# Gated complex sequence mixing with a top-2 mixture-of-experts feed-forward

A Trainium2 kernel in raw Bass, and a series of changes to it. Each change is traced through the code, then its result is given.

The `dispatch` block walks 32 token tiles in four groups of eight. It normalises tokens, makes the router logits, mixes the sequence, and scatters weighted rows into per-expert regions of `rows_dram`, while expert weights are split into a high and a low half in `ew`. The `experts` block then runs 71 row tiles in nine turns: transpose, two up products, Silu, down product and an indirect store. A tail over eight chunks adds the two expert results of each token to `xn`, applies Silu, multiplies by half of `gated` and adds `x`. Each engine runs its own in-order stream, and within a block dependencies between engines are explicit semaphore counts.

## The inputs

The reference program's inputs, by name, type and shape:

~~~text
L0_attn_x: float32 [16, 256, 128]
L0_attn_W_re0: float32 [128, 64]
L0_attn_b_re0: float32 [64]
L0_attn_W_im0: float32 [128, 64]
L0_attn_b_im0: float32 [64]
L0_attn_W_re1: float32 [128, 64]
L0_attn_b_re1: float32 [64]
L0_attn_W_im1: float32 [128, 64]
L0_attn_b_im1: float32 [64]
L0_attn_W_gate: float32 [128, 128]
L0_attn_b_gate: float32 [128]
L0_ffn_Wg: float32 [128, 8]
L0_ffn_bg: float32 [8]
L0_ffn_W1: float32 [8, 128, 512]
L0_ffn_W2: float32 [8, 512, 128]
L0_ffn_W3: float32 [8, 128, 512]
~~~

## The kernel

This version passes the check below. Parts that the changes do not touch are left out, as marked.

~~~python
from contextlib import ExitStack
import numpy as np
import concourse.bass as bass
import concourse.mybir as mybir
F32 = mybir.dt.float32
F32R = mybir.dt.float32r
BF16 = mybir.dt.bfloat16
I32 = mybir.dt.int32
U32 = mybir.dt.uint32
ALU = mybir.AluOpType
ACT = mybir.ActivationFunctionType
X = mybir.AxisListType.X
P = 128
B, S, D = 16, 256, 128
TOK = B * S
NT = TOK // P
E, K, HID = 8, 2, 512
NC = HID // P
SC = 2
DP = D // SC
UW = 2 * SC * DP
GT = 8
NG = NT // GT
GB = GT // 2
HT4 = GT // 2
ROW = D + 1
REG = TOK + P
IDLE = E * REG
J = K * TOK // P + E - 1
TURN = 8
TURNS = -(-J // TURN)
LAST = J - (TURNS - 1) * TURN
CT = 4
CHUNKS = NT // CT
PART = NT // (TURNS - 1)
EC = 3 * NC
EW = EC * P
DUMP = K * TOK
EPS = 1e-5
LOWEST = -3.0e38
R_VALS = np.linspace(0.999, 0.9, SC)
TH_VALS = np.linspace(0.01, 1.0, SC)
# ... lines 43 to 54 left out
def build(nc, x, w_re0, b_re0, w_im0, b_im0, w_re1, b_re1, w_im1, b_im1, w_gate, b_gate,
          w_g, b_g, w1, w2, w3, mix, mix_sums, out):
    rows_dram = nc.dram_tensor("rows_dram", (IDLE + P, ROW), F32).ap()
    y_dram = nc.dram_tensor("y_dram", (K * TOK, D), F32).ap()
    xn_dram = nc.dram_tensor("xn_dram", (TOK, D), F32).ap()
# ... lines 60 to 64 left out
    with ctx:
        def keep(name, shape, dt):
            return ctx.enter_context(nc.sbuf_tensor(name, shape, dt))
        def sem(name):
            return ctx.enter_context(nc.semaphore(name))
# ... lines 70 to 73 left out
        banks = [ctx.enter_context(nc.psum_tensor(f"bank{i}", [P, 512], F32)) for i in range(8)]
# ... lines 75 to 79 left out
def dispatch(nc, sem, banks, ident, ew, gated, plan, rows_dram, xn_tiles, x_tiles,
             w_proj, b_proj, w_gate, b_gate, w_g, b_g, w1, w2, w3, mix, mix_sums):
    ctx = ExitStack()
    with ctx:
        def sb(name, shape, dt):
            return ctx.enter_context(nc.sbuf_tensor(name, shape, dt))
        PW = UW + E
# ... lines 87 to 156 left out
        PAIRS = (2, 3, 0, 1)
# ... lines 158 to 187 left out
        FIRST = 2
        N_CONSTS = 8
        block = ctx.enter_context(nc.Block())
        @block.sync
        def _(sp):
            def tokens(q):
                if q > 1:
                    sp.wait_ge(xn_done, (q - 1) * GT)
                sp.dma_start(x_in_sb[:, q % 2], x_tiles[:, q * GT:(q + 1) * GT, :]).then_inc(x_in[q % 2], 16)
            def weights(e):
                j = e % 2
                if e >= FIRST + 2:
                    sp.wait_ge(w_lo_done, e - 1 - FIRST)
                elif e >= 2:
                    sp.wait_ge(w_lo_first, e - 1)
                for m, w in enumerate((w1, w3)):
                    sp.dma_start(ew_raw[:, j, m * HID:(m + 1) * HID], w[e]).then_inc(w_in[j], 16)
                sp.dma_start(ew_raw[:, j, 2 * HID:EW].rearrange("p (c d) -> p c d", c=NC),
                             w2[e].rearrange("(c p) d -> p c d", p=P)).then_inc(w_in[j], 16)
            tokens(0)
            sp.dma_start(g_bias[:], b_g.partition_broadcast(P)).then_inc(consts_in, 16)
            tokens(1)
            sp.dma_start(sums, mix_sums).then_inc(consts_in, 16)
            for n, b in enumerate(b_proj):
                sp.dma_start(pbias[n % 2:n % 2 + 1, (n // 2) * DP:(n // 2 + 1) * DP],
                             b.unsqueeze(0)).then_inc(consts_in, 16)
            sp.dma_start(gate_raw, w_gate).then_inc(consts_in, 16)
            sp.dma_start(gbias_raw, b_gate.unsqueeze(1)).then_inc(consts_in, 16)
            weights(0)
            weights(1)
            for q in range(NG):
                sp.wait_ge(xn_done, q * GT + GT)
                sp.dma_start(xn_tiles[:, q * GT:(q + 1) * GT, :], xn[:, q % 2]).then_inc(xn_out[q % 2], 16)
                if q + 2 < NG:
                    tokens(q + 2)
                if q + 1 < NG:
                    weights(2 * q + 2)
                    weights(2 * q + 3)
            sp.wait_ge(filled, 1)
            sp.wait_ge(made, 5)
            sp.dma_start(rows_dram[IDLE:IDLE + P, :], pad_row[:]).then_inc(pad_out, 16)
            sp.wait_ge(planned, 3)
            starts = nc.values_load_multi_w_load_instructions(
                plan[0:1, 2 * J:2 * J + E], engines=[mybir.EngineType.SP], min_val=0, max_val=IDLE - P,
                skip_runtime_bounds_check_because="a count of rows is at most TOK")[1]
            for start in starts:
                sp.dma_start(rows_dram[bass.ds(start, P), :], pad_row[:]).then_inc(pad_out, 16)
            sp.wait_ge(pad_out, 16 * (E + 1))
            for k in range(2):
                sp.wait_ge(xn_out[k], 16 * (NG // 2))
        @block.gpsimd
        def _(pool):
            pool.memset(ones, 1.0).then_inc(filled, 1)
            pool.memset(half_power[:], -0.5).then_inc(filled, 1)
            pool.wait_ge(filled, 2)
            pool.affine_select(out=ident[:], in_=ones, compare_op=ALU.is_equal, fill=0.0, base=0,
                               pattern=[[-1, P]], channel_multiplier=1).then_inc(made, 1)
            def inverse_deviation(q):
                pool.wait_ge(var_done, q + 1)
                if q:
                    pool.wait_ge(xn_done, q * GT)
                pool.tensor_tensor(rstd[:], var_eps[:], half_power[:], ALU.pow).then_inc(rstd_done, 1)
            inverse_deviation(0)
            pool.memset(ones_bf[:], 1.0).then_inc(filled, 1)
            pool.memset(keep_sum[:], 1.0).then_inc(filled, 1)
            pool.memset(mask[:], 0.0).then_inc(filled, 1)
            pool.memset(pad_row[:], 0.0).then_inc(filled, 1)
            pool.iota(first_key[:], [[-1, E]], base=E, channel_multiplier=0,
                      allow_small_or_imprecise_dtypes=True).then_inc(made, 1)
            pool.iota(region[:], [[REG, E]], base=0, channel_multiplier=0,
                      allow_small_or_imprecise_dtypes=True).then_inc(made, 1)
            pool.wait_ge(filled, 6)
            pool.affine_select(out=before[:], in_=ones_bf[:], compare_op=ALU.is_gt, fill=0.0, base=0,
                               pattern=[[1, P]], channel_multiplier=-1).then_inc(made, 1)
            pool.iota(pad_row[:, D:ROW].bitcast(U32), [[0, 1]], base=DUMP, channel_multiplier=1).then_inc(made, 1)
            pool.memset(keep_sum[:, :, 0:1], 0.0).then_inc(made, 1)
            pool.iota(dest[:], [[TOK, K], [1, GT]], base=0, channel_multiplier=NT,
                      allow_small_or_imprecise_dtypes=True).then_inc(made, 1)
            pool.iota(steps[:], [[1, J]], base=0, channel_multiplier=0,
                      allow_small_or_imprecise_dtypes=True).then_inc(made, 1)
            for e in range(FIRST):
                pool.wait_ge(w_hi_done, e + 1)
                pool.tensor_tensor(ew[:, e * EC:(e + 1) * EC, 1], ew_raw[:, e % 2].rearrange("p (c d) -> p c d", c=EC),
                                   ew[:, e * EC:(e + 1) * EC, 0].bitcast(F32), ALU.subtract
                                   ).then_inc(w_lo_first, 1)
            inverse_deviation(1)
            for q in range(NG):
                k = q % 2
                pool.wait_ge(idx_done, q + 1)
                pool.wait_ge(dest_done, q + 1)
                for n in range(K * GT):
                    i, slot = n // K, n % K
                    pool.wait_ge(row_done, q * K * GT + n + 1)
                    at = slot * GT + i
                    pool.indirect_dma_start(
                        out=rows_dram[:, :],
                        out_offset=bass.IndirectOffsetOnAxis(ap=slot_row[:, k, at:at + 1], axis=0),
                        in_=rows[:, k, at, :], in_offset=None).then_inc(sent[k], 16)
                    if n == 2 and q:
                        pool.wait_ge(sent[1 - k], 16 * K * GT * ((q + 1) // 2))
                        pool.sem_inc(groups_sent, 1)
                    if n == K * GT - 3 and q + 2 < NG:
                        inverse_deviation(q + 2)
            for k in range(2):
                pool.wait_ge(sent[k], 16 * K * GT * (NG // 2))
        @block.scalar
        def _(act):
# ... lines 295 to 299 left out
            act.wait_ge(proj_in, 16 * 5)
            act.activation(route_hi_lo[:, 0:E], proj_raw[:, UW:PW], ACT.Copy).then_inc(split_hi, 1)
            act.activation(proj_hi[:], proj_raw[:, 0:UW], ACT.Copy).then_inc(split_hi, 1)
            def weights_hi(e):
                act.wait_ge(w_in[e % 2], (e // 2 + 1) * 48)
                act.activation(ew[:, e * EC:(e + 1) * EC, 0], ew_raw[:, e % 2].rearrange("p (c d) -> p c d", c=EC),
                               ACT.Copy).then_inc(w_hi_done, 1)
            def gate_tanh(q):
                for half in range(2):
                    act.wait_ge(gate_ready, q * 2 + half + 1)
                    if q == 0:
                        act.wait_ge(split_lo, 4)
                    act.activation(tanh_t[:, 2 * q + half], gate_bank[half][:], ACT.Tanh, scale=0.5, bias=gbias[:]
                                   ).then_inc(tanh_done, 1)
            def tokens_hi(q):
                for half in range(2):
                    act.wait_ge(xt_ready, q * 2 + half + 1)
                    act.activation(xt_hi[:, half], xt_bank[half][:], ACT.Copy).then_inc(xt_hi_done, 1)
            def h_out(q, tb):
                act.wait_ge(h_ready, q * 2 + tb + 1)
                if q and tb == 0:
                    act.wait_ge(gated_done, q * 2)
                act.activation(h[:].rearrange("p (b t) d -> p t b d", t=2)[:, tb],
                               h_bank[tb][:].rearrange("p (b d) -> p b d", b=GB), ACT.Copy
                               ).then_inc(h_done, 1)
            def h_hi(q):
                for half in range(2):
                    act.wait_ge(ht_ready, q * 2 + half + 1)
                    act.activation(ht_hi[:, half], ht_bank[half][:], ACT.Copy).then_inc(ht_hi_done, 1)
            def projection_hi(q, first, end):
                for n in range(first, end):
                    act.wait_ge(u_ready, q * (GT // 2) + n + 1)
                    p = PAIRS[n]
                    act.activation(u_hi[:, 2 * p:2 * p + 2], u_bank[p][:].rearrange("p (i d) -> p i d", i=2),
                                   ACT.Copy).then_inc(u_hi_done, 1)
            def weighted_rows(q, first, end):
                for n in range(first, end):
                    i, slot = n // K, n % K
                    act.activation(rows[:, q % 2, slot * GT + i, 0:D], xn[:, q % 2, i], ACT.Copy,
                                   scale=weight[:, slot, i:i + 1]).then_inc(row_done, 1)
            def setup():
                act.wait_ge(consts_in, 16 * N_CONSTS)
                act.activation(gate_hi[:], gate_raw, ACT.Copy).then_inc(split_hi, 1)
                act.wait_ge(made, 1)
                act.activation(ident_r[:], ident[:], ACT.Copy).then_inc(split_hi, 1)
                act.wait_ge(mix_in, 16)
                act.activation(mix_hi[:], mix_raw, ACT.Copy).then_inc(mix_hi_done, 1)
                act.wait_ge(hb_ready, 1)
                act.activation(h_bias_hi[:].rearrange("p t d -> p (t d)"), h_bank[0][:, 0:2 * D], ACT.Copy
                               ).then_inc(hb_hi_done, 1)
            for q in range(NG):
                tokens_hi(q)
                if q == 0:
                    setup()
                else:
                    weighted_rows(q - 1, 4 if q > 1 else 12, K * GT)
                weights_hi(2 * q)
                weights_hi(2 * q + 1)
                if q:
                    h_out(q - 1, 0)
                else:
                    projection_hi(0, 0, 2)
                act.wait_ge(gap_done, q + 1)
                act.activation(ratio[:], gap[:], ACT.Exp).then_inc(exp_done, 1)
                if q:
                    h_out(q - 1, 1)
                else:
                    projection_hi(0, 2, GT // 2)
                act.wait_ge(weight_done, q * 2 + 2)
                if q > 1:
                    act.wait_ge(groups_sent, q - 1)
                weighted_rows(q, 0, 2 if q else 12)
                if q:
                    h_hi(q - 1)
                    projection_hi(q, 0, 2)
                    weighted_rows(q, 2, 4)
                    gate_tanh(q - 1)
                    projection_hi(q, 2, GT // 2)
            weighted_rows(NG - 1, 4, K * GT)
            for tb in range(2):
                h_out(NG - 1, tb)
            h_hi(NG - 1)
            gate_tanh(NG - 1)
        @block.vector
        def _(dve):
            def statistics(q, first, end):
                if first == 0:
                    dve.wait_ge(x_in[q % 2], q // 2 * 16 + 16)
                for i in range(first, end):
                    dve.bn_stats(stats[:, i], x_in_sb[:, q % 2, i]).then_inc(stats_done, 1)
            def next_statistics(q, i):
                if q + 1 < NG:
                    statistics(q + 1, i, i + 1)
            def deviation(q):
                dve.wait_ge(stats_done, q * GT + GT)
                dve.sem_inc(stats_seen, 1)
                for i in range(GT):
                    dve.bn_aggr(moments[:, i], stats[:, i]).then_inc(moments_done, 1)
            def variance(q):
                dve.wait_ge(moments_done, q * GT + GT)
                dve.tensor_scalar(var_eps[:], moments[:, :, 1], EPS, None, ALU.add).then_inc(var_done, 1)
            def projection_lo(q, n):
                dve.wait_ge(u_hi_done, q * (GT // 2) + n + 1)
                p = PAIRS[n]
                dve.tensor_tensor(u_lo[:, 2 * p:2 * p + 2], u_bank[p][:].rearrange("p (i d) -> p i d", i=2),
                                  u_hi[:, 2 * p:2 * p + 2].bitcast(F32), ALU.subtract).then_inc(u_lo_done, 1)
            def weights_lo(e):
                if e < FIRST:
                    return
                dve.wait_ge(w_hi_done, e + 1)
                dve.tensor_tensor(ew[:, e * EC:(e + 1) * EC, 1], ew_raw[:, e % 2].rearrange("p (c d) -> p c d", c=EC),
                                  ew[:, e * EC:(e + 1) * EC, 0].bitcast(F32), ALU.subtract
                                  ).then_inc(w_lo_done, 1)
            def h_lo(q, half):
                dve.wait_ge(ht_hi_done, q * 2 + half + 1)
                dve.tensor_tensor(ht_lo[:, half], ht_bank[half][:], ht_hi[:, half].bitcast(F32),
                                  ALU.subtract).then_inc(ht_lo_done, 1)
            def gated_half(q, half):
                dve.wait_ge(tanh_ready, q * 2 + half + 1)
                dve.scalar_tensor_tensor(
                    out=gated[:, q * GT + half * HT4:q * GT + (half + 1) * HT4, :].rearrange("p i d -> p (i d)"),
                    in0=gate_bank[half][:], scalar=1.0,
                    in1=h[:, half * HT4:(half + 1) * HT4].rearrange("p i d -> p (i d)"),
                    op0=ALU.add, op1=ALU.mult).then_inc(gated_done, 1)
            chained = [0]
            def chain(ins):
                ins.then_inc(route, 1)
                chained[0] += 1
            def chain_wait():
                dve.wait_ge(route, chained[0])
# ... lines 430 to 432 left out
            for q in range(NG):
# ... lines 434 to 439 left out
                    dve.tensor_scalar(xn[:, k, i], x_in_sb[:, k, i], moments[:, i, 0:1], rstd[:, i:i + 1],
                                      ALU.subtract, ALU.mult).then_inc(xn_done, 1)
                if q == 0:
                    dve.wait_ge(split_hi, 2)
                    dve.tensor_tensor(route_hi_lo[:, E:2 * E], proj_raw[:, UW:PW],
                                      route_hi_lo[:, 0:E].bitcast(F32), ALU.subtract).then_inc(split_lo, 1)
                    dve.tensor_tensor(proj_lo[:], proj_raw[:, 0:UW], proj_hi[:].bitcast(F32), ALU.subtract
                                      ).then_inc(split_lo, 1)
                else:
                    projection_lo(q - 1, 2)
                    if q > 1:
                        gated_half(q - 2, 1)
                for half in range(2):
                    dve.wait_ge(xt_hi_done, q * 2 + half + 1)
                    dve.tensor_tensor(xt_lo[:, half], xt_bank[half][:], xt_hi[:, half].bitcast(F32),
                                      ALU.subtract).then_inc(xt_lo_done, 1)
                if q:
                    projection_lo(q - 1, 3)
                if q > 1:
                    gated_half(q - 2, 0)
                if q == 0:
                    dve.wait_ge(consts_in, 16 * N_CONSTS)
                    dve.tensor_scalar(gbias[:], gbias_raw, 0.5, None, ALU.mult).then_inc(split_lo, 1)
                    dve.wait_ge(split_hi, 3)
                    dve.tensor_tensor(gate_lo[:], gate_raw, gate_hi[:].bitcast(F32), ALU.subtract
                                      ).then_inc(split_lo, 1)
                    dve.wait_ge(mix_hi_done, 1)
                    dve.tensor_tensor(mix_lo[:], mix_raw, mix_hi[:].bitcast(F32), ALU.subtract
                                      ).then_inc(mix_lo_done, 1)
# ... lines 469 to 479 left out
                dve.wait_ge(logits_done, q * 2 + 1)
                dve.tensor_tensor(logits[:], parts[:, 1], logits[:], ALU.add).then_inc(logits_done, 1)
                dve.wait_ge(logits_done, q * 2 + 2)
                for s, l in enumerate((logits, logits2)):
# ... lines 484 to 531 left out
                chain(dve.tensor_tensor(position[:], pos_at.rearrange("p (e i) -> p e i", e=E),
                                        region[:].unsqueeze(2).broadcast_to([P, E, GT]), ALU.add))
                chain_wait()
                dve.tensor_scalar(dest[:], dest[:], float(GT), None, ALU.add).then_inc(dest_done, 1)
                chain(dve.tensor_tensor(picked[:], chosen[:],
                                        position[:].rearrange("p e i -> p i e").unsqueeze(1)
                                        .broadcast_to([P, K, GT, E]), ALU.mult))
                dve.tensor_copy(mask[:, :, 0], prefix[:, :, GT]).then_inc(counts_in, 1)
                chain_wait()
                with nc.allow_low_precision(reason="a whole number below 2^24, summed in float32"):
                    dve.tensor_reduce(slot_row[:, k], picked[:].rearrange("p s i e -> p (s i) e"), X, ALU.add
                                      ).then_inc(idx_done, 1)
                weights_lo(2 * q + 1)
                if q:
                    h_lo(q - 1, 0)
                    h_lo(q - 1, 1)
                projection_lo(q, 0)
                projection_lo(q, 1)
                dve.wait_ge(counts_in, q + 1)
            for half in (1, 0):
                gated_half(NG - 2, half)
            for n in (2, 3):
                projection_lo(NG - 1, n)
            done = [0]
            def then(ins):
                ins.then_inc(planning, 1)
                done[0] += 1
                dve.wait_ge(planning, done[0])
            dve.wait_ge(count_ready, 1)
            then(dve.tensor_copy(count[:], pos_at[0:1, 0:E]))
            then(dve.tensor_scalar(padded[:], count[:], float(P - 1), None, ALU.add))
            then(dve.tensor_scalar(tiles_i[:], padded[:], 7, None, ALU.arith_shift_right))
            then(dve.tensor_copy(tiles_f[:], tiles_i[:]))
# ... lines 565 to 569 left out
            then(dve.tensor_tensor(jumped, passed, jump[:].unsqueeze(1).broadcast_to([1, J, E]),
                                   ALU.mult))
            then(dve.tensor_reduce(plan_f[:, 0], jumped, X, ALU.add))
            then(dve.tensor_reduce(plan_f[:, 1], passed, X, ALU.add))
            then(dve.scalar_tensor_tensor(out=plan_g, in0=steps[:], scalar=float(P), in1=plan_f[:, 0],
                                          op0=ALU.mult, op1=ALU.add))
            dve.tensor_scalar(plan[:, 0:J], plan_g, float(IDLE), None, ALU.min).then_inc(planned, 1)
            dve.tensor_scalar(plan[:, J:2 * J], plan_f[:, 1], float(E - 1), float(2 * EW), ALU.min, ALU.mult
                              ).then_inc(planned, 1)
            dve.tensor_tensor(plan[:, 2 * J:], count[:], region[0:1, :], ALU.add).then_inc(planned, 1)
            for half in range(2):
                h_lo(NG - 1, half)
            for half in range(2):
                gated_half(NG - 1, half)
        @block.tensor
        def _(pe):
            def product(to, lhs, rhs, first=True, last=True):
                (a_hi, a_lo), (b_hi, b_lo) = lhs, rhs
                pe.matmul(to, a_hi, b_hi, start=first, stop=False, skip_group_check=True)
                pe.matmul(to, a_hi, b_lo, start=False, stop=False, skip_group_check=True)
                return pe.matmul(to, a_lo, b_hi, start=False, stop=last, skip_group_check=True)
            def mixing(q, tb):
                if q:
                    pe.wait_ge(gated_done, q * 2)
                to = h_bank[tb][:].rearrange("p (b d) -> p b d", b=GB)
                for n, b in enumerate((h_bias_hi, h_bias_lo)):
                    pe.matmul(to, ident_r[:], b[:, tb].unsqueeze(1).broadcast_to([P, GB, D]),
                              start=(n == 0), stop=False, skip_group_check=True)
                pe.wait_ge(u_lo_done, (q + 1) * (GT // 2))
                halves = [(0, 1), (1, 0)] if tb else [(0, 0)]
                for i in range(SC):
                    to = h_bank[tb][:].rearrange("p (b s c) -> p b s c", b=GB, s=SC)[:, :, i]
                    terms = [(src, blk, part) for src, blk in halves for part in range(2)]
                    for n, (src, blk, part) in enumerate(terms):
                        at = ((i * 2 + part) * 2 + blk) * P
                        col = (i * 2 + part) * DP
                        u = [t[:].rearrange("p (b t) c -> p t b c", t=2)[:, src, :, col:col + DP]
                             for t in (u_hi, u_lo)]
                        mm = product(to, (mix_hi[:, at:at + P], mix_lo[:, at:at + P]), u,
                                     False, n == len(terms) - 1)
                mm.then_inc(h_ready, 1)
            def tokens_t(q):
                for half in range(2):
                    pe.wait_ge(xn_done, q * GT + (half + 1) * HT4)
                    for i in range(HT4):
                        t = pe.transpose(xt_bank[half][:, i * P:(i + 1) * P], xn[:, q % 2, half * HT4 + i], ident[:])
                    t.then_inc(xt_ready, 1)
# ... lines 617 to 631 left out
            def tanh_back(q):
                for half in range(2):
# ... lines 634 to 637 left out
                    t.then_inc(tanh_ready, 1)
            def projection(q, first, end):
                for n in range(first, end):
                    p = PAIRS[n]
# ... lines 642 to 655 left out
                pe.wait_ge(split_lo, 2)
            pe.wait_ge(made, 1)
            for q in range(NG):
                tokens_t(q)
                if q == 0:
                    bias_of_h()
                if q:
                    pe.wait_ge(idx_done, q)
                if q > 1:
                    pe.wait_ge(gated_done, (q - 1) * 2 - 1)
                for i in range(GT):
                    half, at = i // HT4, (i % HT4) * P
                    pe.wait_ge(xt_lo_done, q * 2 + half + 1)
                    to = logits_at[:, 2 * i * E:2 * (i + 1) * E]
                    pe.matmul(to, xt_hi[:, half, at:at + P], route_hi_lo[:], start=True, stop=False,
                              skip_group_check=True)
                    mm = pe.matmul(to[:, 0:E], xt_lo[:, half, at:at + P], route_hi_lo[:, 0:E], start=False,
                                   stop=True, skip_group_check=True)
                mm.then_inc(logits_ready, 1)
                if q:
# ... lines 676 to 681 left out
                pe.matmul(to, before[:], mask[:, :, 1:GT + 1], start=True, stop=False)
                pe.matmul(to, ones_bf[:], prefix[:, :, 0:GT], start=False, stop=True).then_inc(pos_ready, 1)
                if q:
                    h_t(q - 1)
# ... lines 686 to 694 left out
            pe.wait_ge(counts_in, NG)
            pe.wait_ge(gated_done, (NG - 1) * 2)
            pe.wait_ge(idx_done, NG)
            pe.matmul(pos_at[:, 0:E], ones_bf[:], mask[:, :, 0], start=True, stop=True).then_inc(count_ready, 1)
            mixing(NG - 1, 0)
            mixing(NG - 1, 1)
# ... lines 701 to 703 left out
def experts(nc, sem, banks, ident, ew, gated, plan, rows_dram, y_dram, x_tiles, xn_tiles,
            y_tiles, out_tiles):
    ctx = ExitStack()
    with ctx:
        def sb(name, shape, dt):
            return ctx.enter_context(nc.sbuf_tensor(name, shape, dt))
# ... lines 710 to 720 left out
        a_bank, c_bank, ht_bank = banks[0:2], banks[2:4], banks[4:6]
        xt_bank, y_bank = banks[6], banks[7]
        row_in = [sem(f"row_in{k}") for k in range(TURN)]
        y_out = [sem(f"y_out{k}") for k in range(TURN)]
        xt_ready, xt_hi_done, xt_lo_done = sem("e_xt_ready"), sem("e_xt_hi_done"), sem("e_xt_lo_done")
        a_ready, silu_done = sem("a_ready"), sem("silu_done")
        c_ready, hid_done = sem("c_ready"), sem("hid_done")
        ht_ready, ht_hi_done, ht_lo_done = sem("e_ht_ready"), sem("e_ht_hi_done"), sem("e_ht_lo_done")
        y_ready, y_done, y_seen = sem("y_ready"), sem("y_done"), sem("y_seen")
        tail_in, stored = sem("tail_in"), sem("stored")
        pair_in = [sem(f"pair_in{c}") for c in range(CHUNKS)]
        part_sum_done, sum_done, silu2_done = sem("part_sum_done"), sem("sum_done"), sem("silu2_done")
        prod_done, last_sum_ready, res_done = sem("prod_done"), sem("last_sum_ready"), sem("res_done")
        block = ctx.enter_context(nc.Block())
        def tiles(eng, turn, head=1):
            for g in range(head):
                turn(g, TURN)
            with eng.Fori(head, TURNS - 1) as g:
                turn(g, TURN)
            return turn(TURNS - 1, LAST)
        def chunk_of(t, c):
            return t[:, c * CT:(c + 1) * CT, :].rearrange("p i d -> p (i d)")
        def has(j, back):
            return not isinstance(j, int) or 0 <= j - back < J
        def loaded(eng, first, count, most):
            return nc.values_load_multi_w_load_instructions(
                plan[0:1, bass.ds(first, count)], engines=[eng], min_val=0, max_val=most,
                skip_runtime_bounds_check_because="the plan is clamped to this range on the chip")[1]
        def all_results_out(eng):
            for k in range(TURN):
                eng.wait_ge(y_out[k], 16 * (TURNS if k < LAST else TURNS - 1))
        def load_pair(eng, c):
            eng.dma_start(pair[:, :, c * CT:(c + 1) * CT, :], y_tiles[:, :, c * CT:(c + 1) * CT, :]
                          ).then_inc(pair_in[c], 16)
        @block.sync
        def _(sp):
            def turn(g, n):
                starts = loaded(mybir.EngineType.SP, g * TURN, n, IDLE)
                for k in range(n):
                    if not isinstance(g, int) or g:
                        sp.wait_ge(y_out[k], g * 16)
                    sp.dma_start(row[:, k], rows_dram[bass.ds(starts[k], P), :]).then_inc(row_in[k], 16)
                    if k == TURN // 2 and (not isinstance(g, int) or g):
                        part = bass.ds(g * PART - PART, PART)
                        sp.dma_start(x_all[:, part, :], x_tiles[:, part, :]).then_inc(tail_in, 16)
                        sp.dma_start(xn_all[:, part, :], xn_tiles[:, part, :]).then_inc(tail_in, 16)
            tiles(sp, turn)
            all_results_out(sp)
            for c in range(0, CHUNKS, 2):
                load_pair(sp, c)
            for c in range(CHUNKS):
                sp.wait_ge(res_done, c + 1)
                sp.dma_start(out_tiles[:, c * CT:(c + 1) * CT, :], pair[:, 0, c * CT:(c + 1) * CT, :]
                             ).then_inc(stored, 16)
            sp.wait_ge(stored, 16 * CHUNKS)
        @block.gpsimd
        def _(pool):
            def turn(g, n):
                for k in range(n):
                    pool.wait_ge(y_done, g * TURN + k + 1)
                    pool.sem_inc(y_seen, 1)
                    pool.indirect_dma_start(
                        out=y_dram[:, :],
                        out_offset=bass.IndirectOffsetOnAxis(ap=row[:, k, D:ROW].bitcast(U32), axis=0),
                        in_=y[:, k], in_offset=None,
                        bounds_check=DUMP - 1, oob_is_err=False).then_inc(y_out[k], 16)
            tiles(pool, turn, head=0)
            pool.wait_ge(tail_in, 32 * (TURNS - 1))
            for c in range(CHUNKS):
                pool.wait_ge(pair_in[c], 16)
                pool.tensor_tensor(chunk_of(pair[:, 1], c), chunk_of(pair[:, 1], c), chunk_of(xn_all, c), ALU.add
                                   ).then_inc(part_sum_done, 1)
        @block.scalar
        def _(act):
            act.preload_act_table(ACT.Silu)
            act.sem_inc(a_ready, 1)
            act.sem_inc(ht_ready, 2)
            def row_hi(j):
                act.wait_ge(xt_ready, j + 2)
                b = (k_of[0] + 1) % 2
                act.activation(xt_hi[:, b], xt_bank[:, 0:P], ACT.Copy).then_inc(xt_hi_done, 1)
            def hidden_hi(j):
                act.wait_ge(ht_ready, j + 2)
                b = (k_of[0] - 1) % 2
                act.activation(ht_hi[:, b], ht_bank[b][:], ACT.Copy).then_inc(ht_hi_done, 1)
            k_of = [-1]
            def turn(g, n):
                for k in range(n):
                    j = g * TURN + k
                    k_of[0] = k
                    if has(j, -1):
                        row_hi(j)
                    act.wait_ge(a_ready, j + 2)
                    act.activation(silu[:, k % 2], a_bank[k % 2][:], ACT.Silu).then_inc(silu_done, 1)
                    if has(j, 1):
                        hidden_hi(j)
            row_hi(-1)
            tiles(act, turn)
            k_of[0] = LAST
            hidden_hi(J)
            all_results_out(act)
            for c in range(1, CHUNKS, 2):
                load_pair(act, c)
            def silu_of_sum(c):
                act.wait_ge(sum_done, c + 1)
                act.activation(chunk_of(pair[:, 1], c), chunk_of(pair[:, 0], c), ACT.Silu).then_inc(silu2_done, 1)
            silu_of_sum(0)
            for c in range(CHUNKS):
                if c + 1 < CHUNKS:
                    silu_of_sum(c + 1)
                act.wait_ge(last_sum_ready, c + 1)
                act.activation(chunk_of(pair[:, 0], c), banks[c][:], ACT.Copy).then_inc(res_done, 1)
        @block.vector
        def _(dve):
            dve.sem_inc(silu_done, 1)
            dve.sem_inc(c_ready, 1)
            dve.sem_inc(ht_hi_done, 2)
            dve.sem_inc(y_ready, 3)
            def row_lo(j, b):
                dve.wait_ge(xt_hi_done, j + 2)
                dve.tensor_tensor(xt_lo[:, b], xt_bank[:, 0:P], xt_hi[:, b].bitcast(F32), ALU.subtract
                                  ).then_inc(xt_lo_done, 1)
            def hidden_lo(j, b):
                dve.wait_ge(ht_hi_done, j + 2)
                dve.tensor_tensor(ht_lo[:, b], ht_bank[b][:], ht_hi[:, b].bitcast(F32), ALU.subtract
                                  ).then_inc(ht_lo_done, 1)
            def result(j, g, k):
                dve.wait_ge(y_ready, j + 2)
                if not isinstance(g, int) or g:
                    dve.wait_ge(y_out[k], g * 16)
                dve.tensor_reduce(y[:, k], y_bank[:, 0:2 * D].rearrange("p (a d) -> p d a", a=2), X, ALU.add
                                  ).then_inc(y_done, 1)
            def turn(g, n):
                for k in range(n):
                    j = g * TURN + k
                    if has(j, -1):
                        row_lo(j, (k + 1) % 2)
                    dve.wait_ge(silu_done, j + 2)
                    dve.wait_ge(c_ready, j + 2)
                    dve.tensor_tensor(hid[:, k % 2], c_bank[k % 2][:], silu[:, k % 2], ALU.mult
                                      ).then_inc(hid_done, 1)
                    if has(j, 2):
                        result(j, g if k >= 2 else g - 1, (k - 2) % TURN)
                    if has(j, 1):
                        hidden_lo(j, (k - 1) % 2)
            row_lo(-1, 0)
            tiles(dve, turn, head=2)
            result(J, TURNS - 1, LAST - 2)
            hidden_lo(J, (J - 1) % 2)
            result(J + 1, TURNS - 1, LAST - 1)
            def total(c):
                dve.wait_ge(part_sum_done, c + 1)
                dve.tensor_tensor(chunk_of(pair[:, 0], c), chunk_of(pair[:, 0], c), chunk_of(pair[:, 1], c), ALU.add
                                  ).then_inc(sum_done, 1)
            def finish(c):
                dve.wait_ge(silu2_done, c + 1)
                dve.scalar_tensor_tensor(out=chunk_of(pair[:, 0], c), in0=chunk_of(pair[:, 1], c), scalar=0.5,
                                         in1=chunk_of(gated, c), op0=ALU.mult, op1=ALU.mult).then_inc(prod_done, 1)
            total(0)
            for c in range(CHUNKS):
                if c + 1 < CHUNKS:
                    total(c + 1)
                finish(c)
        @block.tensor
        def _(pe):
            pe.sem_inc(hid_done, 1)
            pe.sem_inc(ht_lo_done, 2)
            def transpose_row(g, k):
                pe.wait_ge(row_in[k], g * 16 + 16)
                pe.transpose(xt_bank[:, 0:P], row[:, k, 0:D], ident[:]).then_inc(xt_ready, 1)
            def chunk(col, c, part, n=1):
                at = bass.ds(col + (2 * c + part) * P, (2 * n - 1) * P) if n > 1 else None
                if n > 1:
                    w = flat[:, bass.ds(col + 2 * c * P + part * P, 2 * n * P)] if part == 0 else \
# ... lines 895 to 898 left out
            def up(b, col):
                for c, bank, ready in ((0, a_bank[b], a_ready), (NC, c_bank[b], c_ready)):
# ... lines 901 to 903 left out
                    pe.matmul(to, xt_lo[:, b], hi, start=False, stop=False)
                    pe.matmul(to, xt_hi[:, b], lo, start=False, stop=True).then_inc(ready, 1)
            def transpose_hidden(j, b):
                pe.wait_ge(hid_done, j + 1)
                for c in range(NC):
                    t = pe.transpose(ht_bank[b][:, c * P:(c + 1) * P], hid[:, b, c * P:(c + 1) * P], ident[:])
                t.then_inc(ht_ready, 1)
            def down(j, b, col):
                pe.wait_ge(ht_lo_done, j + 1)
                for c in range(NC):
                    w = chunk(col, 2 * NC + c, 0)
                    hi, lo = ht_hi[:, b, c * P:(c + 1) * P], ht_lo[:, b, c * P:(c + 1) * P]
                    pe.matmul(y_bank[:, 0:2 * D], hi, w, start=(c == 0), stop=False, skip_group_check=True)
                    mm = pe.matmul(y_bank[:, 0:D], lo, w[:, 0:D], start=False, stop=(c == NC - 1),
                                   skip_group_check=True)
                mm.then_inc(y_ready, 1)
            def turn(g, n):
                lead = 2 if not isinstance(g, int) or g else 0
                columns = loaded(mybir.EngineType.PE, g * TURN + (J - lead), n + lead, (E - 1) * 2 * EW)
                for k in range(n):
                    j = g * TURN + k
                    pe.wait_ge(xt_lo_done, j + 1)
                    if has(j, -1):
                        transpose_row(g if k < TURN - 1 else g + 1, (k + 1) % TURN)
                    up(k % 2, columns[k + lead])
                    if has(j, 1):
                        transpose_hidden(j, (k - 1) % 2)
                    if has(j, 2):
                        down(j, k % 2, columns[k + lead - 2])
                return columns
            transpose_row(0, 0)
            columns = tiles(pe, turn)
            transpose_hidden(J, (J - 1) % 2)
            down(J, (J - 2) % 2, columns[LAST])
            down(J + 1, (J - 1) % 2, columns[LAST + 1])
            def lay(values, c, first):
                return pe.matmul(banks[c][:], ident[:], chunk_of(values, c), start=first, stop=not first,
                                 skip_group_check=True)
            pe.wait_ge(y_done, J)
            pe.wait_ge(tail_in, 32 * (TURNS - 1))
            for c in range(CHUNKS):
                lay(x_all, c, True)
            for c in range(CHUNKS):
                pe.wait_ge(prod_done, c + 1)
                lay(pair[:, 0], c, False).then_inc(last_sum_ready, 1)
_INS = ["L0_attn_x", "L0_attn_W_re0", "L0_attn_b_re0", "L0_attn_W_im0", "L0_attn_b_im0", "L0_attn_W_re1",
        "L0_attn_b_re1", "L0_attn_W_im1", "L0_attn_b_im1", "L0_attn_W_gate", "L0_attn_b_gate", "L0_ffn_Wg",
        "L0_ffn_bg", "L0_ffn_W1", "L0_ffn_W2", "L0_ffn_W3"]
def kernel(**inputs):
    import concourse.bacc as bacc
    from concourse.bass_utils import run_bass_kernel_spmd
    nc = bacc.Bacc("TRN2", target_bir_lowering=False, num_devices=1)
    blocks, sums = mixing_tables()
    arrays = {f"in_{name}": np.ascontiguousarray(inputs[name]) for name in _INS}
    arrays["mix_blocks"], arrays["mix_sums"] = blocks, sums
    args = [nc.dram_tensor(name, a.shape, mybir.dt.from_np(a.dtype), kind="ExternalInput").ap()
            for name, a in arrays.items()]
    args.append(nc.dram_tensor("out", (B, S, D), F32, kind="ExternalOutput").ap())
# ... lines 962 to 965 left out
~~~

## The check

Each version is built for the chip and then run in the instruction-level simulator with its race detector on. The run must end, and the outputs must be finite and agree with the reference within bounds. A version can fail by a data race (a PSUM bank conflict among them), a semaphore race, a deadlock, NaN or inf, wrong values, a read of memory that it has not written, or a refusal by the build. The simulator fills memory that was never written with NaN and refuses most reads of bytes that still belong to an earlier tile.

## Change 1, to the kernel above

~~~diff
--- before.py
+++ after.py
@@ -446,17 +446,15 @@
                     dve.tensor_tensor(proj_lo[:], proj_raw[:, 0:UW], proj_hi[:].bitcast(F32), ALU.subtract
                                       ).then_inc(split_lo, 1)
                 else:
+                    if q > 1:
+                        gated_half(q - 2, 0)
+                        gated_half(q - 2, 1)
                     projection_lo(q - 1, 2)
-                    if q > 1:
-                        gated_half(q - 2, 1)
+                    projection_lo(q - 1, 3)
                 for half in range(2):
                     dve.wait_ge(xt_hi_done, q * 2 + half + 1)
                     dve.tensor_tensor(xt_lo[:, half], xt_bank[half][:], xt_hi[:, half].bitcast(F32),
                                       ALU.subtract).then_inc(xt_lo_done, 1)
-                if q:
-                    projection_lo(q - 1, 3)
-                if q > 1:
-                    gated_half(q - 2, 0)
                 if q == 0:
                     dve.wait_ge(consts_in, 16 * N_CONSTS)
                     dve.tensor_scalar(gbias[:], gbias_raw, 0.5, None, ALU.mult).then_inc(split_lo, 1)
@@ -541,7 +539,6 @@
                 with nc.allow_low_precision(reason="a whole number below 2^24, summed in float32"):
                     dve.tensor_reduce(slot_row[:, k], picked[:].rearrange("p s i e -> p (s i) e"), X, ALU.add
                                       ).then_inc(idx_done, 1)
-                weights_lo(2 * q + 1)
                 if q:
                     h_lo(q - 1, 0)
                     h_lo(q - 1, 1)
~~~

In the vector stream this change issues both `gated_half` calls and `projection_lo(q - 1, 3)` ahead of the `xt_lo` subtractions, and takes out the `weights_lo(2 * q + 1)` call. Two things are to be checked: whether `gated_done` at each tensor-engine wait covers the `gate_bank` half then reused, and whether every expert's low half of `ew` is written and `w_lo_done` reaches each count awaited in `weights`.

`gated_half` adds one to `gated_done` per half, and in the loop half 0 now comes before half 1. Before the logits the tensor engine awaits `(q - 1) * 2 - 1`, a count that leaves out half 1 of group `q - 2`. The logits matmuls also await `xt_lo_done`, whose subtractions are issued behind both halves. The Trainium skill (PSUM — Partial Sum Buffer) states that VectorE's queue is strict FIFO, so both `gate_bank` reads are over.

From expert 4 on, `weights(e)` awaits `w_lo_done` at `e - 1 - FIRST`, one increment for each of experts 2 to `e - 2`. The removed call served experts 3, 5 and 7; the call for the even experts is among the lines left out and stays. `weights(4)` needs 1 and `weights(5)` needs 2, which experts 2 and 4 supply. `weights(6)` needs 3 and finds 2.

The third increment is left to `weights_lo(6)`, which awaits `w_hi_done` at 7. That count comes from `weights_hi(6)`, which awaits `w_in[0]` at 4 * 48 = 192, and those loads stand behind the wait in `weights(6)`. The circle is closed. The unwritten low halves of experts 3, 5 and 7 are a second fault, but `experts` is never reached.

Verdict: it deadlocks.

Result: the version deadlocked.

~~~text
DeadlockException: Deadlock detected!
simulate(): machine quiescent with 44 timeline(s) still parked — deadlock:
  core 0 I-1046: parked on SemWait { wait: SyncWait { sync_type: semaphore, id: 154, ant_name: Some("w_hi_done"), wait_mode: sem_ge_imm, wait_value: Some(7), wait_reg: None }, receive_overhead_ns: 7 }
  core 0 I-1048: parked on DeviceAcquire { device: Engine { engine: DVE, component: WAIT_STAGE }, role: OTHER, parts: DeviceParts { mask: 65535, mode: 0 } }
  core 0 I-1050: parked on DeviceAcquire { device: Engine { engine: DVE, component: WAIT_STAGE }, role: OTHER, parts: DeviceParts { mask: 65535, mode: 0 } }
  core 0 I-1552: parked on DeviceAcquire { device: Engine { engine: PE, component: WAIT_STAGE }, role: OTHER, parts: DeviceParts { mask: 65535, mode: 0 } }
[cut]
~~~

## Change 2, to the kernel above

~~~diff
--- before.py
+++ after.py
@@ -729,8 +729,8 @@
         y_ready, y_done, y_seen = sem("y_ready"), sem("y_done"), sem("y_seen")
         tail_in, stored = sem("tail_in"), sem("stored")
         pair_in = [sem(f"pair_in{c}") for c in range(CHUNKS)]
-        part_sum_done, sum_done, silu2_done = sem("part_sum_done"), sem("sum_done"), sem("silu2_done")
-        prod_done, last_sum_ready, res_done = sem("prod_done"), sem("last_sum_ready"), sem("res_done")
+        pair_sum_done, sum_ready, silu2_done = sem("pair_sum_done"), sem("sum_ready"), sem("silu2_done")
+        prod_done, res_done = sem("prod_done"), sem("res_done")
         block = ctx.enter_context(nc.Block())
         def tiles(eng, turn, head=1):
             for g in range(head):
@@ -785,11 +785,10 @@
                         in_=y[:, k], in_offset=None,
                         bounds_check=DUMP - 1, oob_is_err=False).then_inc(y_out[k], 16)
             tiles(pool, turn, head=0)
-            pool.wait_ge(tail_in, 32 * (TURNS - 1))
-            for c in range(CHUNKS):
+            for c in range(1, CHUNKS, 2):
                 pool.wait_ge(pair_in[c], 16)
-                pool.tensor_tensor(chunk_of(pair[:, 1], c), chunk_of(pair[:, 1], c), chunk_of(xn_all, c), ALU.add
-                                   ).then_inc(part_sum_done, 1)
+                pool.tensor_tensor(chunk_of(pair[:, 1], c), chunk_of(pair[:, 0], c), chunk_of(pair[:, 1], c), ALU.add
+                                   ).then_inc(pair_sum_done, 1)
         @block.scalar
         def _(act):
             act.preload_act_table(ACT.Silu)
@@ -821,15 +820,9 @@
             all_results_out(act)
             for c in range(1, CHUNKS, 2):
                 load_pair(act, c)
-            def silu_of_sum(c):
-                act.wait_ge(sum_done, c + 1)
-                act.activation(chunk_of(pair[:, 1], c), chunk_of(pair[:, 0], c), ACT.Silu).then_inc(silu2_done, 1)
-            silu_of_sum(0)
             for c in range(CHUNKS):
-                if c + 1 < CHUNKS:
-                    silu_of_sum(c + 1)
-                act.wait_ge(last_sum_ready, c + 1)
-                act.activation(chunk_of(pair[:, 0], c), banks[c][:], ACT.Copy).then_inc(res_done, 1)
+                act.wait_ge(sum_ready, c + 1)
+                act.activation(chunk_of(pair[:, 1], c), banks[c][:], ACT.Silu).then_inc(silu2_done, 1)
         @block.vector
         def _(dve):
             dve.sem_inc(silu_done, 1)
@@ -868,19 +861,15 @@
             result(J, TURNS - 1, LAST - 2)
             hidden_lo(J, (J - 1) % 2)
             result(J + 1, TURNS - 1, LAST - 1)
-            def total(c):
-                dve.wait_ge(part_sum_done, c + 1)
-                dve.tensor_tensor(chunk_of(pair[:, 0], c), chunk_of(pair[:, 0], c), chunk_of(pair[:, 1], c), ALU.add
-                                  ).then_inc(sum_done, 1)
-            def finish(c):
+            for c in range(CHUNKS):
                 dve.wait_ge(silu2_done, c + 1)
+                if c == 0:
+                    dve.wait_ge(tail_in, 32 * (TURNS - 1))
                 dve.scalar_tensor_tensor(out=chunk_of(pair[:, 0], c), in0=chunk_of(pair[:, 1], c), scalar=0.5,
                                          in1=chunk_of(gated, c), op0=ALU.mult, op1=ALU.mult).then_inc(prod_done, 1)
-            total(0)
-            for c in range(CHUNKS):
-                if c + 1 < CHUNKS:
-                    total(c + 1)
-                finish(c)
+                dve.wait_ge(prod_done, c + 1)
+                dve.tensor_tensor(chunk_of(pair[:, 0], c), chunk_of(pair[:, 0], c), chunk_of(x_all, c), ALU.add
+                                  ).then_inc(res_done, 1)
         @block.tensor
         def _(pe):
             pe.sem_inc(hid_done, 1)
@@ -936,16 +925,20 @@
             transpose_hidden(J, (J - 1) % 2)
             down(J, (J - 2) % 2, columns[LAST])
             down(J + 1, (J - 1) % 2, columns[LAST + 1])
-            def lay(values, c, first):
-                return pe.matmul(banks[c][:], ident[:], chunk_of(values, c), start=first, stop=not first,
+            def lay(values, c, first=False, last=False):
+                return pe.matmul(banks[c][:], ident[:], chunk_of(values, c), start=first, stop=last,
                                  skip_group_check=True)
             pe.wait_ge(y_done, J)
             pe.wait_ge(tail_in, 32 * (TURNS - 1))
             for c in range(CHUNKS):
-                lay(x_all, c, True)
+                lay(xn_all, c, first=True)
             for c in range(CHUNKS):
-                pe.wait_ge(prod_done, c + 1)
-                lay(pair[:, 0], c, False).then_inc(last_sum_ready, 1)
+                if c % 2:
+                    pe.wait_ge(pair_sum_done, c // 2 + 1)
+                else:
+                    pe.wait_ge(pair_in[c], 16)
+                    lay(pair[:, 0], c)
+                lay(pair[:, 1], c, last=True).then_inc(sum_ready, 1)
 _INS = ["L0_attn_x", "L0_attn_W_re0", "L0_attn_b_re0", "L0_attn_W_im0", "L0_attn_b_im0", "L0_attn_W_re1",
         "L0_attn_b_re1", "L0_attn_W_im1", "L0_attn_b_im1", "L0_attn_W_gate", "L0_attn_b_gate", "L0_ffn_Wg",
         "L0_ffn_bg", "L0_ffn_W1", "L0_ffn_W2", "L0_ffn_W3"]
~~~

This change sums `xn_all` and both parts of `pair` in `banks[c]`, odd chunks being pre-added on gpsimd, applies Silu from the bank, and adds `x_all` on the vector engine. Two things are to be checked: whether `banks[c]` holds the complete sum when `sum_ready` is incremented, and whether all reads of a `pair` chunk have ended before the scalar and vector engines overwrite it.

`lay(xn_all, c, first=True)` starts all eight banks after `tail_in` reaches 32 * 8 = 256. An even chunk then waits for `pair_in[c]` and adds `pair[:, 0]` and `pair[:, 1]`. An odd chunk waits for `pair_sum_done` at `c // 2 + 1`, which is 1 to 4 for chunks 1, 3, 5 and 7, and gpsimd produces exactly those four in that order; it then adds the summed `pair[:, 1]`. `sum_ready` hangs on the last matmul, and the Trainium skill (TensorE: Matmul & The Clock Gate) says matmuls end in program order. The bank holds all three terms at `sum_ready` `c + 1`.

The scalar engine overwrites `pair[:, 1]` after that count, so the matmul reads have ended, and so has gpsimd's odd read, which `pair_sum_done` put before them. The vector engine overwrites `pair[:, 0]` after `silu2_done` `c + 1`, later still. It waits for `prod_done` before adding `x_all` and for `tail_in` before the first chunk. The store waits for `res_done`, now incremented by that add.

Verdict: it passes the check.

Result: the version passed the check.

## Change 3, to the kernel above

~~~diff
--- before.py
+++ after.py
@@ -352,7 +352,7 @@
                 if q == 0:
                     setup()
                 else:
-                    weighted_rows(q - 1, 4 if q > 1 else 12, K * GT)
+                    weighted_rows(q - 1, 6 if q > 1 else 4, K * GT)
                 weights_hi(2 * q)
                 weights_hi(2 * q + 1)
                 if q:
@@ -363,19 +363,19 @@
                 act.activation(ratio[:], gap[:], ACT.Exp).then_inc(exp_done, 1)
                 if q:
                     h_out(q - 1, 1)
+                    h_hi(q - 1)
                 else:
                     projection_hi(0, 2, GT // 2)
                 act.wait_ge(weight_done, q * 2 + 2)
                 if q > 1:
                     act.wait_ge(groups_sent, q - 1)
-                weighted_rows(q, 0, 2 if q else 12)
-                if q:
-                    h_hi(q - 1)
+                weighted_rows(q, 0, 4)
+                if q:
                     projection_hi(q, 0, 2)
-                    weighted_rows(q, 2, 4)
+                    weighted_rows(q, 4, 6)
                     gate_tanh(q - 1)
                     projection_hi(q, 2, GT // 2)
-            weighted_rows(NG - 1, 4, K * GT)
+            weighted_rows(NG - 1, 6, K * GT)
             for tb in range(2):
                 h_out(NG - 1, tb)
             h_hi(NG - 1)
~~~

This change redistributes the `weighted_rows` ranges over the scalar loop and moves `h_hi(q - 1)` ahead of the `weight_done` wait. Two things are to be checked: whether the ranges cover each group's `K * GT` rows once, in the order in which gpsimd counts `row_done`, and whether `ht_ready` for `q - 1` can be reached without any row of group `q`.

Each group has `K * GT` = 16 rows. Group 0 gets rows 0 to 3 in loop 0 and 4 to 15 at the head of loop 1. Groups 1 and 2 get 0 to 3 and then 4 to 5 in their own loop, and 6 to 15 at the head of the next. Group 3 gets 0 to 5 in loop 3 and 6 to 15 after it. Every head call precedes `weighted_rows(q, 0, 4)`, and the ScalarE queue is strict FIFO, so `row_done` reaches `q * K * GT + n + 1` exactly with row `n` of group `q`.

`h_hi(q - 1)` now stands behind `h_out(q - 1, 0)`, the Exp and `h_out(q - 1, 1)`, so `h` and `exp_done` are already supplied when it waits for `ht_ready`. `row_done` of group `q` is awaited by gpsimd, whose group `q` yields `sent`, `groups_sent` at `q` and `inverse_deviation(q + 2)`, all of which serve later groups. The deviation of group `q` itself follows row 13 of group `q - 2`, issued a loop earlier. The `groups_sent` wait still guards the reused half of `rows`.

Verdict: it passes the check.

Result: the version passed the check.
